# A change to a kernel

A Trainium2 kernel in raw Bass. Each change is traced through the code before it is run; then its result is given, and at the end why.

## The inputs

From the reference program:

~~~python
kernel_name = 'mk_prb_d1_jaxref_r8_1775c2'
~~~

The reference program's inputs, by name, type and shape:

~~~text
L0_attn_hidden_states: float32 [8, 256, 128]
L0_attn_Wq: float32 [128, 128]
L0_attn_Wf: float32 [128, 128]
L0_attn_Wi: float32 [128, 128]
L0_attn_g_weight: float32 [128]
L0_attn_Wo: float32 [128, 128]
L0_ffn_centroids: float32 [8, 128]
L0_ffn_Wp: float32 [128, 128]
L0_ffn_bp: float32 [128]
L0_ffn_W1: float32 [8, 128, 512]
L0_ffn_b1: float32 [8, 512]
L0_ffn_W2: float32 [8, 512, 128]
L0_ffn_b2: float32 [8, 128]
~~~

## The kernel

This version passes the check below. Parts that the changes do not touch are left out, as marked.

~~~python
from contextlib import ExitStack
import numpy as np
import concourse.bass as bass
from concourse import mybir
F32 = mybir.dt.float32
F32R = mybir.dt.float32r
I32 = mybir.dt.int32
U32 = mybir.dt.uint32
ALU = mybir.AluOpType
ACT = mybir.ActivationFunctionType
AX = mybir.AxisListType
P = 128
def gla_and_routed_experts(
    nc: bass.Bass,
    x_in: bass.AP,
    wq_in: bass.AP,
    wf_in: bass.AP,
    wi_in: bass.AP,
    gw_in: bass.AP,
    wo_in: bass.AP,
    cent_in: bass.AP,
    wp_in: bass.AP,
# ... lines 23 to 28 left out
):
    BATCH, T, D = x_in.shape
    H = 8
    DK = D // H
    E, _, F = w1_in.shape
    N = BATCH * T
    NB = N // P
    GB = 2
    G = BATCH // GB
    GT = GB * T
    BPG = GT // P
    TOPK = 2
    TILES = (N * TOPK + E * (P - 1)) // P
    FC = F // P
    RING = 4
    TP = T + 2
    LN_EPS = RMS_EPS = 1e-5
    MAX_NORM, BALL_EPS, NORM_CAP = 0.95, 1e-7, 0.99
    ARG_MIN = float(np.float32(1.0) + np.float32(BALL_EPS))
    FAR = 1e30
    RSQRT_GUESS = float(0x5F3759DF)
    NEWTON = 3
    RMS_STEPS = 3 + 3 * NEWTON
    RANK_AT = 6
    QSCALE = float(DK) ** -0.5
    assert D == P and GT == 512 and F == 512 and TILES == 39 and DK * H == D
    ROWS_OUT = TOPK * N
    xs_dram = nc.dram_tensor("rows_by_expert", (TILES * P, D + 1), F32).ap()
    ys_dram = nc.dram_tensor("expert_rows_out", (ROWS_OUT, D), F32).ap()
    with ExitStack() as ctx:
        def sb(name, shape, dt=F32):
            return ctx.enter_context(nc.sbuf_tensor(name, shape, dt))
        def sem(name):
            return ctx.enter_context(nc.semaphore(name))
        bank = [ctx.enter_context(nc.psum_tensor(f"bank{i}", [P, 512], F32)) for i in range(8)]
        x_sb = sb("x_sb", [P, NB, D])
        xn = sb("xn", [P, NB, D + 1])
        xn_t = sb("xn_t", [P, G, GT])
        acc = x_sb
# ... lines 68 to 72 left out
        wq = sb("wq", [P, D])
        wf = sb("wf", [P, D])
        wi = sb("wi", [P, D])
        wp = sb("wp", [P, D])
# ... lines 77 to 79 left out
        bp = sb("bp", [P, 1])
# ... lines 81 to 86 left out
        ones = sb("ones", [P, P])
        before = sb("before", [P, P])
# ... lines 89 to 96 left out
        q_t = sb("q_t", [P, G, GT])
        gate = sb("gate", [P, BATCH, TP])
        v_t = sb("v_t", [P, BATCH, TP + 1])
# ... lines 100 to 102 left out
        sig_q = sb("sig_q", [P, 2, GT])
# ... lines 104 to 109 left out
        xp_t = sb("xp_t", [P, 2, GT])
        xp_sq = sb("xp_sq", [P, 2, GT])
# ... lines 112 to 117 left out
        c_n2 = sb("c_n2", [P, E])
# ... lines 119 to 126 left out
        weight = sb("weight", [P, TOPK, NB])
# ... lines 128 to 145 left out
        y_rows = sb("y_rows", [P, TOPK, NB, D])
# ... lines 147 to 152 left out
        s_const = sem("s_const")
# ... lines 154 to 159 left out
        s_pp = sem("s_pp")
        s_fp = sem("s_fp")
        s_ip = sem("s_ip")
        s_qp = sem("s_qp")
        s_xp = sem("s_xp")
        s_rp = sem("s_rp")
        s_gate = sem("s_gate")
        s_v = sem("s_v")
        s_sigq = sem("s_sigq")
        s_q = sem("s_q")
        s_dvf = sem("s_dvf")
        s_dvh = sem("s_dvh")
        s_dvl = sem("s_dvl")
        s_spread = sem("s_spread")
        s_gwo = sem("s_gwo")
        s_cp = sem("s_cp")
        s_cpt = sem("s_cpt")
        s_cpe = sem("s_cpe")
        s_route = sem("s_route")
        s_rank = sem("s_rank")
# ... lines 180 to 187 left out
        s_qv = sem("s_qv")
        s_ot = sem("s_ot")
        s_osq = sem("s_osq")
        s_att = sem("s_att")
        s_rms = sem("s_rms")
        s_acc = sem("s_acc")
# ... lines 194 to 197 left out
        s_b1 = sem("s_b1")
# ... lines 199 to 206 left out
        s_yb = sem("s_yb")
        s_ys = [sem(f"s_ys{i}") for i in range(RING)]
        s_yg = [sem(f"s_yg{g}") for g in range(G)]
        s_fin = sem("s_fin")
        s_out = sem("s_out")
        x_rows = x_in.rearrange("b t d -> (b t) d").rearrange("(n p) d -> p n d", p=P)
        out_rows = out.rearrange("b t d -> (b t) d").rearrange("(n p) d -> p n d", p=P)
        LAG = 3
        ROUNDS = (TILES - LAG) // RING
# ... lines 216 to 219 left out
        def _(sp):
            sp.dma_start(cent[:], cent_in).then_inc(s_cent, 16)
            for g in range(G):
                sp.dma_start(x_sb[:, g * BPG:(g + 1) * BPG, :], x_rows[:, g * BPG:(g + 1) * BPG, :]).then_inc(s_x[g], 16)
                if g == 0:
                    sp.dma_start(b1_rows[:], b1_in.rearrange("e (c p) -> (e c) p", p=P)).then_inc(s_b1in, 16)
                    sp.dma_start(wp[:], wp_in).then_inc(s_wproj, 16)
                    sp.dma_start(wf[:], wf_in).then_inc(s_wproj, 16)
                    sp.dma_start(wi[:], wi_in).then_inc(s_wproj, 16)
                    sp.dma_start(wq[:], wq_in).then_inc(s_wproj, 16)
                    sp.dma_start(bp[:], bp_in.rearrange("(p o) -> p o", o=1)).then_inc(s_wproj, 16)
            sp.wait_ge(s_zero, 1)
            sp.dma_start(xs_dram.rearrange("(n p) d -> p n d", p=P),
                         no_rows[:].unsqueeze(1).to_broadcast([P, TILES, D + 1])).then_inc(s_zfill, 16)
            sp.dma_start(wo[:], wo_in).then_inc(s_wo, 16)
            sp.dma_start(gw[:], gw_in.rearrange("(p o) -> p o", o=1)).then_inc(s_wo, 16)
            sp.dma_start(w1[:], w1_in.rearrange("e d f -> d e f")).then_inc(s_wexp, 16)
            sp.dma_start(w2[:].rearrange("p e (c d) -> p e c d", c=FC),
                         w2_in.rearrange("e (c p) d -> p e c d", p=P)).then_inc(s_wexp, 16)
            sp.dma_start(b2[:].rearrange("p e f -> p (e f)"),
                         b2_in.rearrange("e f -> (e f)").partition_broadcast(P)).then_inc(s_wexp, 16)
            def load_rows(t, u):
                sp.dma_start(xs[u][:], xs_dram[bass.ds(t * P, P), :]).then_inc(s_xs[u], 16)
            sp.wait_ge(s_sent, 16 * TOPK * NB)
            for t in range(RING):
                load_rows(t, t)
            with sp.Fori(1, ROUNDS) as i:
                for u in range(RING):
                    t = RING * i + u
                    sp.wait_ge(s_tr, t - RING + 1)
                    sp.wait_ge(s_place, t - RING + 1)
                    load_rows(t, u)
            for t in range(RING * ROUNDS, TILES):
                sp.wait_ge(s_tr, t - RING + 1)
                sp.wait_ge(s_place, t - RING + 1)
                load_rows(t, t % RING)
            for u in range(RING):
                sp.wait_ge(s_ys[u], 16 * len(range(u, TILES, RING)))
            ys_rows = ys_dram.rearrange("(k n p) d -> p k n d", k=TOPK, p=P)
            for g in range(G):
                for k in range(TOPK):
                    sp.dma_start(y_rows[:, k, g * BPG:(g + 1) * BPG, :], ys_rows[:, k, g * BPG:(g + 1) * BPG, :]).then_inc(s_yg[g], 16)
            for g in range(G):
                sp.wait_ge(s_fin, g + 1)
                sp.dma_start(out_rows[:, g * BPG:(g + 1) * BPG, :], acc[:, g * BPG:(g + 1) * BPG, :]).then_inc(s_out, 16)
            sp.wait_ge(s_out, 16 * G)
        @block.gpsimd
        def _(pool):
            step = [0]
            def link(ins):
                step[0] += 1
                ins.then_inc(s_const, 1)
                pool.wait_ge(s_const, step[0])
            nc.gpsimd.memset(ones[:], 1.0).then_inc(s_const, 1)
            step[0] += 1
            link(nc.gpsimd.memset(ident[:], 0.0))
            link(nc.gpsimd.affine_select(out=ident[:], in_=ident[:], compare_op=ALU.not_equal, fill=1.0,
                                         base=0, pattern=[[-1, P]], channel_multiplier=1))
            link(nc.gpsimd.memset(no_rows[:, 0:D], 0.0))
            nc.gpsimd.memset(no_rows[:, D:D + 1].bitcast(I32), ROWS_OUT).then_inc(s_zero, 1)
            link(nc.gpsimd.affine_select(out=before[:], in_=ones[:], compare_op=ALU.is_gt, fill=0.0,
                                         base=0, pattern=[[1, P]], channel_multiplier=-1))
            link(nc.gpsimd.iota(iota_e[:], [[1, E]], base=0, channel_multiplier=0, allow_small_or_imprecise_dtypes=True))
            link(nc.gpsimd.iota(iota_e8[:], [[1, E]], base=E, channel_multiplier=0, allow_small_or_imprecise_dtypes=True))
            link(nc.gpsimd.iota(tile_row[:], [[P, TILES]], base=0, channel_multiplier=0, allow_small_or_imprecise_dtypes=True))
            link(nc.gpsimd.memset(not_first[:], 1.0))
            link(nc.gpsimd.memset(not_first[:, :, 0], 0.0))
            link(nc.gpsimd.memset(v_t[:, :, 0:1], 0.0))
            link(nc.gpsimd.memset(v_t[:, :, T + 1:TP + 1], 0.0))
            link(nc.gpsimd.memset(gate[:, :, 0:1], 0.0))
            link(nc.gpsimd.memset(gate[:, :, T + 1:TP], 0.0))
            ho = head_ones[:].rearrange("p (h d) -> p h d", h=H)
            link(nc.gpsimd.affine_select(out=ho, in_=ones[:].rearrange("p (h d) -> p h d", h=H), compare_op=ALU.is_ge,
                                         fill=0.0, base=0, pattern=[[-DK, H], [0, DK]], channel_multiplier=1))
# ... lines 294 to 304 left out
            for g in range(G):
                bs = slice(g * GB, (g + 1) * GB)
                pool.wait_ge(s_v, g + 1)
                nc.gpsimd.tensor_tensor(dv_f[:, g % 2], v_t[:, bs, 0:TP], v_t[:, bs, 1:TP + 1], ALU.subtract).then_inc(s_dvf, 1)
                pool.wait_ge(s_dvf, g + 1)
                pool.wait_ge(s_dvh, g + 1)
                nc.gpsimd.tensor_tensor(dv_lo[:, bs, :], dv_f[:, g % 2], dv_hi[:, bs, :].bitcast(F32), ALU.subtract).then_inc(s_dvl, 1)
            pool.wait_ge(s_xn, G)
            for k in range(TOPK):
                if k > 0:
                    pool.wait_ge(s_sent, 16 * k * NB)
                nc.gpsimd.iota(xn[:, :, D].bitcast(I32), [[P, NB]], base=k * N, channel_multiplier=1).then_inc(s_ids, 1)
                pool.wait_ge(s_ids, k + 1)
                if k == 0:
                    pool.wait_ge(s_pos, 1)
                    pool.wait_ge(s_zfill, 16)
                for n in range(NB):
                    nc.gpsimd.indirect_dma_start(
                        out=xs_dram, out_offset=bass.IndirectOffsetOnAxis(ap=pos[:, k, n:n + 1], axis=0),
                        in_=xn[:, n, :], in_offset=None).then_inc(s_sent, 16)
            last_row = pool.alloc_register("last_row")
            limit = pool.alloc_register("limit")
            pool.reg_mov(last_row, ROWS_OUT - 1)
            def return_rows(t, u):
                pool.wait_ge(s_yb, t + 1)
                pool.reg_add(limit, last_row, 0)
                nc.gpsimd.indirect_dma_start(
                    out=ys_dram, out_offset=bass.IndirectOffsetOnAxis(ap=place_y[u][:, 0:1], axis=0),
                    in_=yb[u][:], in_offset=None, bounds_check=pool.snap(limit, min_val=0, max_val=ROWS_OUT - 1), oob_is_err=False).then_inc(s_ys[u], 16)
            with pool.Fori(0, ROUNDS) as i:
                for u in range(RING):
                    return_rows(RING * i + u, u)
            for t in range(RING * ROUNDS, TILES):
                return_rows(t, t % RING)
        IDENT, CONSTS = 3, 19
        @block.scalar
        def _(act):
            for g in range(G):
                bs = slice(g * GB, (g + 1) * GB)
                act.wait_ge(s_xtp, g + 1)
                nc.scalar.copy(xn_t[:, g, :], bank[g % 2][:]).then_inc(s_xnt, 1)
                act.wait_ge(s_wproj, 16 * 5)
                act.wait_ge(s_pp, g + 1)
                if g >= 2:
                    act.wait_ge(s_rp, g - 1)
                nc.scalar.activation(xp_t[:, g % 2], bank[2][:], ACT.Identity, bias=bp[:, 0:1])
                nc.scalar.activation(xp_sq[:, g % 2], bank[2][:], ACT.Square, bias=bp[:, 0:1]).then_inc(s_xp, 1)
                act.wait_ge(s_fp, g + 1)
                if g == 0:
                    act.wait_ge(s_const, CONSTS)
                nc.scalar.activation(gate[:, bs, 1:T + 1], bank[3][:].rearrange("p (b t) -> p b t", b=GB),
                                     ACT.Sigmoid).then_inc(s_gate, 1)
                act.wait_ge(s_ip, g + 1)
                nc.scalar.copy(v_t[:, bs, 1:T + 1], bank[4][:].rearrange("p (b t) -> p b t", b=GB)).then_inc(s_v, 1)
                act.wait_ge(s_qp, g + 1)
                if g >= 2:
                    act.wait_ge(s_q, g - 1)
                nc.scalar.activation(sig_q[:, g % 2], bank[5][:], ACT.Sigmoid).then_inc(s_sigq, 1)
                act.wait_ge(s_dvf, g + 1)
                nc.scalar.copy(dv_hi[:, bs, :], dv_f[:, g % 2]).then_inc(s_dvh, 1)
            act.wait_ge(s_const, CONSTS)
            nc.scalar.copy(spread[:], spread_f).then_inc(s_spread, 1)
            act.wait_ge(s_wo, 32)
            nc.scalar.activation(gwo[:], wo[:], ACT.Copy, scale=gw[:, 0:1]).then_inc(s_gwo, 1)
            def attention(g):
                act.wait_ge(s_ot, g + 1)
                nc.scalar.activation(o_sq[:], o_t[:], ACT.Square).then_inc(s_osq, 1)
            def turn(s, u):
                act.wait_ge(s_tr, s + 1)
                nc.scalar.copy(xs_t[u % 2][:], bank[4 + u % 2][:, 0:P]).then_inc(s_xst, 1)
            def gelu(t, u):
                act.wait_ge(s_hb, t + 1)
                nc.scalar.activation(hg[u], hb[u % 2][:], ACT.Gelu).then_inc(s_hg, 1)
            attention(0)
            with act.Fori(1, G - 1) as g:
                attention(g)
            turn(0, 0)
            turn(1, 1)
            gelu(0, 0)
            act.wait_ge(s_l1, 1)
            turn(2, 2)
            gelu(1, 1)
            def steps(i):
                for u in range(RING):
                    s = RING * i + LAG + u
                    act.wait_ge(s_l1, s - 1)
                    turn(s, (LAG + u) % RING)
                    if not isinstance(s, int) or s > 4:
                        act.wait_ge(s_l2, s - 4)
                    gelu(s - 1, (LAG + u - 1) % RING)
            steps(0)
            with act.Fori(1, ROUNDS) as i:
                steps(i)
            act.wait_ge(s_l2, TILES - 4)
            gelu(TILES - 1, (TILES - 1) % RING)
            attention(G - 1)
        @block.tensor
        def _(pe):
            pe.wait_ge(s_const, IDENT)
            def turn_group(g):
                pe.wait_ge(s_xn, g + 1)
                if g >= 2:
                    pe.wait_ge(s_xnt, g - 1)
                for j in range(BPG):
                    last = nc.tensor.transpose(bank[g % 2][:, j * P:(j + 1) * P], xn[:, g * BPG + j, 0:D], ident[:])
                last.then_inc(s_xtp, 1)
            pe.wait_ge(s_cp, 1)
            nc.tensor.transpose(bank[6][:, 0:E], cent_p[:], ident[0:E, 0:E]).then_inc(s_cpe, 1)
            turn_group(0)
            pe.wait_ge(s_cpt, 1)
            nc.tensor.matmul(bank[6][:, E:2 * E], ones[:], cp_sq[:], start=True, stop=True).then_inc(s_cpe, 1)
            pe.wait_ge(s_b1in, 16)
            nc.tensor.transpose(bank[6][:, 2 * E:2 * E + E * FC], b1_rows[:], ident[0:E * FC, 0:E * FC]).then_inc(s_b1t, 1)
            pe.wait_ge(s_wproj, 16 * 5)
            for g in range(G):
                pe.wait_ge(s_xnt, g + 1)
                for w, b, done, used in ((wp, 2, s_pp, s_xp), (wf, 3, s_fp, s_gate), (wi, 4, s_ip, s_v), (wq, 5, s_qp, s_q)):
                    if g >= 1:
                        pe.wait_ge(used, g)
                    nc.tensor.matmul(bank[b][:], w[:], xn_t[:, g, :], start=True, stop=True).then_inc(done, 1)
                if g + 1 < G:
                    turn_group(g + 1)
                pe.wait_ge(s_xp, g + 1)
                for j in range(BPG):
                    c = (g * BPG + j) * 2 * E
                    nc.tensor.matmul(bank[7][:, c:c + E], xp_t[:, g % 2, j * P:(j + 1) * P], cp_t[:], start=True, stop=True)
                    last = nc.tensor.matmul(bank[7][:, c + E:c + E + 1], xp_sq[:, g % 2, j * P:(j + 1) * P],
                                            ones[:, 0:1], start=True, stop=True)
                last.then_inc(s_rp, 1)
            def ranks():
                pe.wait_ge(s_route, 1)
                chosen = r_big[9][:].rearrange("p n e -> p (n e)")
                nc.tensor.matmul(bank[6][:, 0:NB * E], before[:], chosen, start=True, stop=True)
                nc.tensor.matmul(bank[6][:, NB * E:2 * NB * E], ones[:], chosen, start=True, stop=True).then_inc(s_rank, 1)
            def spread_v(g, j):
                for b in range(GB):
                    rows = [d[:, bass.ds(g * GB + b, 1), :].rearrange("p o t -> p (o t)") for d in (dv_hi, dv_lo)]
                    ps = bank[2 * (j % 2) + b][:, 0:TP]
                    nc.tensor.matmul(ps, spread[:, j, :], rows[0], start=True, stop=False)
                    last = nc.tensor.matmul(ps, spread[:, j, :], rows[1], start=False, stop=True)
                last.then_inc(s_vb, 1)
            def project():
                for j in range(BPG):
                    nc.tensor.matmul(bank[6][:, j:j + 1], o_sq[:, j * P:(j + 1) * P], ones[:, 0:1], start=True, stop=True)
                for j in range(BPG):
                    last = nc.tensor.matmul(bank[7][:, j * D:(j + 1) * D], o_t[:, j * P:(j + 1) * P], gwo[:],
                                            start=True, stop=True)
                last.then_inc(s_att, 1)
            def attention(g, first, last):
                spread_v(g, 1)
                nc.tensor.matmul(bank[5][:], head_ones[:], q_t[:, bass.ds(g, 1), :].rearrange("p o t -> p (o t)"),
                                 start=True, stop=True).then_inc(s_qsum, 1)
                for j in range(DK):
                    if j + 2 < DK:
                        pe.wait_ge(s_scan, GB * (g * DK + j + 1))
                        spread_v(g, j + 2)
                    elif j + 2 == DK and not last:
                        pe.wait_ge(s_scan, GB * (g * DK + j + 1))
                        spread_v(g + 1, 0)
                    pe.wait_ge(s_qs, g * DK + j + 1)
                    if j == 0 and not first:
                        pe.wait_ge(s_ot, g)
                    nc.tensor.matmul(bank[4][:], gather[:, j, :], qstate[:, j % 2], start=(j == 0),
                                     stop=(j == DK - 1)).then_inc(s_red, 1)
                    if j == 1 and not first and not last:
                        pe.wait_ge(s_osq, g)
                        project()
                    if j == RANK_AT and first:
                        ranks()
                pe.wait_ge(s_scan, GB * (g + 1) * DK)
            pe.wait_ge(s_const, CONSTS)
            pe.wait_ge(s_q, G)
            pe.wait_ge(s_dvl, G)
            pe.wait_ge(s_spread, 1)
            pe.wait_ge(s_gwo, 1)
            pe.wait_ge(s_b1, 1)
            spread_v(0, 0)
            attention(0, True, False)
            pe.wait_ge(s_pos, 1)
            with pe.Fori(1, G - 1) as g:
                attention(g, False, False)
            pe.wait_ge(s_osq, G - 1)
            project()
            def turn(s, u):
                nc.tensor.transpose(bank[4 + u % 2][:, 0:P], xs[u][:, 0:D], ident[:]).then_inc(s_tr, 1)
            def layer1(t, u):
                pe.wait_ge(s_xst, t + 1)
                pe.wait_ge(s_w1, t + 1)
                for c in range(FC):
                    last = nc.tensor.matmul(bank[2 + u % 2][:, c * P:(c + 1) * P], w1_now[u % 2][:, c * P:(c + 1) * P],
                                            xs_t[u % 2][:], start=True, stop=True)
                last.then_inc(s_l1, 1)
            def layer2(t, u, e):
                pe.wait_ge(s_hg, t + 1)
                for c in range(FC):
                    last = nc.tensor.matmul(bank[6 + u % 2][:, 0:D], hg[u][:, c * P:(c + 1) * P],
                                            w2[:, bass.ds(e, 1), c * D:(c + 1) * D].rearrange("p o f -> p (o f)"),
                                            start=(c == 0), stop=(c == FC - 1))
                last.then_inc(s_l2, 1)
            def experts(t, n):
                regs = [pe.alloc_register(f"expert_{k}_{next(serial)}") for k in range(n)]
                pe.load(regs, own[0:1, bass.ds(t, n)])
                return [pe.snap(r, min_val=0, max_val=E - 1) for r in regs]
            pe.wait_ge(s_wexp, 48)
            pe.wait_ge(s_own, 1)
            pe.wait_ge(s_acc, G - 1)
            for t in range(2):
                pe.wait_ge(s_xs[t], 16)
                turn(t, t)
            layer1(0, 0)
            pe.wait_ge(s_xst, 1)
            pe.wait_ge(s_xs[2], 16)
            turn(2, 2)
            layer1(1, 1)
            def steps(i):
                ex = experts(RING * i, RING)
                for u in range(RING):
                    s = RING * i + LAG + u
                    a, b, c = (LAG + u) % RING, (LAG + u - 1) % RING, u
                    pe.wait_ge(s_xs[a], 16 * (i + (LAG + u) // RING + 1))
                    pe.wait_ge(s_xst, s - 1)
                    turn(s, a)
                    pe.wait_ge(s_hb, s - 2)
                    layer1(s - 1, b)
                    if not isinstance(s, int) or s > 4:
                        pe.wait_ge(s_yb, s - 4)
                    layer2(s - 3, c, ex[u])
            steps(0)
            with pe.Fori(1, ROUNDS) as i:
                steps(i)
            ex = experts(TILES - 3, 3)
# ... lines 536 to 541 left out
            attention(G - 1, False, True)
            pe.wait_ge(s_osq, G)
            project()
        @block.vector
        def _(dve):
            chain = [0]
            def link(ins):
                chain[0] += 1
                ins.then_inc(s_dve, 1)
                dve.wait_ge(s_dve, chain[0])
            V = nc.vector
            def rsqrt(y, x, t):
                yield V.tensor_scalar(t.bitcast(I32), x.bitcast(I32), 1, None, ALU.logical_shift_right)
                yield V.tensor_scalar(y.bitcast(I32), t.bitcast(I32), -1.0, RSQRT_GUESS, ALU.mult, ALU.add)
                for _ in range(NEWTON):
                    yield V.tensor_tensor(t, y, y, ALU.mult)
                    yield V.scalar_tensor_tensor(out=t, in0=t, scalar=-0.5, in1=x, op0=ALU.mult, op1=ALU.mult)
                    yield V.scalar_tensor_tensor(out=y, in0=t, scalar=1.5, in1=y, op0=ALU.add, op1=ALU.mult)
            def layernorm(first, last):
                for g in range(first, last):
                    dve.wait_ge(s_x[g], 16)
                    for n in range(g * BPG, (g + 1) * BPG):
                        ins = V.bn_stats(stats[:, n, :], x_sb[:, n, :])
                ns = slice(first * BPG, last * BPG)
                link(ins)
                for n in range(first * BPG, last * BPG):
                    ins = V.bn_aggr(mean_var[:, n, :], stats[:, n, :])
                link(ins)
                link(V.tensor_scalar(var[:, ns], mean_var[:, ns, 1], LN_EPS, None, ALU.add))
                for ins in rsqrt(rstd[:, ns], var[:, ns], halves[:, ns]):
                    link(ins)
                for g in range(first, last):
                    for n in range(g * BPG, (g + 1) * BPG):
                        ins = V.tensor_scalar(xn[:, n, 0:D], x_sb[:, n, :], mean_var[:, n, 0:1], rstd[:, n:n + 1],
                                              ALU.subtract, ALU.mult)
                    ins.then_inc(s_xn, 1)
            dve.wait_ge(s_cent, 16)
            link(V.tensor_tensor(cent_sq[:], cent[:], cent[:], ALU.mult))
# ... lines 580 to 582 left out
            link(V.tensor_scalar(cent_s[:, 3:4], cent_s[:, 2:3], MAX_NORM, 1.0, ALU.mult, ALU.min))
            V.tensor_scalar(cent_p[:], cent[:], cent_s[:, 3:4], None, ALU.mult).then_inc(s_cp, 1)
            layernorm(0, 1)
            dve.wait_ge(s_cpe, 1)
            link(V.tensor_copy(cp_t[:], bank[6][:, 0:E]))
            V.tensor_tensor(cp_sq[:], cp_t[:], cp_t[:], ALU.mult).then_inc(s_cpt, 1)
            layernorm(1, G)
            for g in range(G):
                dve.wait_ge(s_sigq, g + 1)
                V.scalar_tensor_tensor(out=q_t[:, g, :], in0=bank[5][:], scalar=QSCALE, in1=sig_q[:, g % 2],
                                       op0=ALU.mult, op1=ALU.mult).then_inc(s_q, 1)
            dve.wait_ge(s_b1t, 1)
            V.tensor_copy(b1[:].rearrange("p e c -> p (e c)"), bank[6][:, 2 * E:2 * E + E * FC]).then_inc(s_b1, 1)
            dve.wait_ge(s_cpe, 2)
            link(V.tensor_scalar(c_n2[:], bank[6][:, E:2 * E], NORM_CAP, None, ALU.min))
            link(V.tensor_scalar(c_om[:], c_n2[:], -1.0, 1.0, ALU.mult, ALU.add))
            def tok(i):
                return r_tok[i][:].unsqueeze(2).to_broadcast([P, NB, E])
            def exp(a):
                return a[:].unsqueeze(1).to_broadcast([P, NB, E])
            def settled(ins):
                chain[0] += 1
                ins.then_inc(s_dve, 1)
                return chain[0]
            def routing():
# ... lines 608 to 709 left out
                yield
                dve.wait_ge(s_dve, n)
                dve.wait_ge(s_rank, 1)
                rank = bank[6][:, 0:NB * E].rearrange("p (n e) -> p e n", e=E)
                total = bank[6][:, NB * E:2 * NB * E].rearrange("p (n e) -> p e n", e=E)
                n = settled(V.tensor_copy(tot[:], total))
                yield
                dve.wait_ge(s_dve, n)
# ... lines 718 to 725 left out
                SH = P.bit_length() - 1
# ... lines 727 to 763 left out
            def scans(g, j):
                n = g * DK + j
                dve.wait_ge(s_vb, n + 1)
                if not isinstance(n, int) or n >= 4:
                    dve.wait_ge(s_qs, n - 3)
                for b in range(GB):
                    V.tensor_tensor_scan(state[:, j % 4, b, :], gate[:, bass.ds(g * GB + b, 1), :].rearrange("p o t -> p (o t)"),
                                         bank[2 * (j % 2) + b][:, 0:TP], 0.0, ALU.mult, ALU.add).then_inc(s_scan, 1)
            def times_q(g, j):
                n = g * DK + j
                dve.wait_ge(s_scan, GB * (n + 1))
                if not isinstance(n, int) or n >= 2:
                    dve.wait_ge(s_red, n - 1)
                V.tensor_tensor(qstate[:, j % 2].rearrange("p (b t) -> p b t", b=GB), state[:, j % 4, :, 1:T + 1],
                                q_t[:, bass.ds(g, 1), :].rearrange("p o (b t) -> p (o b) t", b=GB),
                                ALU.mult).then_inc(s_qs, 1)
            def finish(g):
                done = RMS_STEPS * g
                dve.wait_ge(s_att, g + 1)
                V.tensor_scalar(rms[:, 0, :], bank[6][:, 0:BPG], 1.0 / D, RMS_EPS, ALU.mult, ALU.add).then_inc(s_rms, 1)
                yield
                dve.wait_ge(s_rms, done + 1)
                for k, ins in enumerate(rsqrt(rms[:, 1, :], rms[:, 0, :], rms[:, 2, :])):
                    ins.then_inc(s_rms, 1)
                    yield
                    dve.wait_ge(s_rms, done + k + 2)
                for j in range(BPG):
                    n = bass.ds(g * BPG + j, 1)
                    ins = V.scalar_tensor_tensor(out=acc[:, n, :].rearrange("p o d -> p (o d)"), in0=bank[7][:, j * D:(j + 1) * D],
                                                 scalar=rms[:, 1, j:j + 1], in1=x_sb[:, n, :].rearrange("p o d -> p (o d)"),
                                                 op0=ALU.mult, op1=ALU.add)
                ins.then_inc(s_acc, 1)
            def attention(g, last, between, start, each):
                for j in range(DK):
                    if j + 1 < DK:
                        scans(g, j + 1)
                    elif not last:
                        scans(g + 1, 0)
                    if j >= start:
                        for _ in range(each):
                            next(between, None)
                    times_q(g, j)
                    if j >= start:
                        for _ in range(each):
                            next(between, None)
                    if j == 1:
                        dve.wait_ge(s_qsum, g + 1)
                        V.tensor_tensor(q_v[:].rearrange("p (b t) -> p b t", b=GB), bank[5][:].rearrange("p (b t) -> p b t", b=GB),
                                        v_t[:, bass.ds(g * GB, GB), 2:T + 2], ALU.mult).then_inc(s_qv, 1)
                for _ in between:
                    pass
                dve.wait_ge(s_red, (g + 1) * DK)
                dve.wait_ge(s_qv, g + 1)
                V.tensor_tensor(o_t[:], bank[4][:], q_v[:], ALU.add).then_inc(s_ot, 1)
            dve.wait_ge(s_gate, G)
            scans(0, 0)
            attention(0, False, routing(), 0, 3)
            with dve.Fori(1, G - 1) as g:
                attention(g, False, finish(g - 1), 2, 1)
            for _ in finish(G - 2):
                pass
            def take_weights(t, u, e):
                V.tensor_copy(w1_now[u % 2][:], w1[:, bass.ds(e, 1), :].rearrange("p o f -> p (o f)")).then_inc(s_w1, 1)
            def take_places(t, u):
                V.tensor_copy(place[u][:], xs[u][:, D:D + 1].bitcast(U32)).then_inc(s_place, 1)
            def bias1(t, u, e):
                dve.wait_ge(s_l1, t + 1)
                V.tensor_tensor(hb[u % 2][:].rearrange("p (c t) -> p c t", c=FC), bank[2 + u % 2][:].rearrange("p (c t) -> p c t", c=FC),
                                b1[:, bass.ds(e, 1), :].rearrange("p o c -> p (o c)").unsqueeze(2).to_broadcast([P, FC, P]),
                                ALU.add).then_inc(s_hb, 1)
            def bias2(t, u, e):
                dve.wait_ge(s_place, t + 1)
                V.tensor_copy(place_y[u][:], place[u][:])
                dve.wait_ge(s_l2, t + 1)
                V.tensor_tensor(yb[u][:], bank[6 + u % 2][:, 0:D], b2[:, bass.ds(e, 1), :].rearrange("p o f -> p (o f)"), ALU.add).then_inc(s_yb, 1)
            def experts(t, n):
                regs = [dve.alloc_register(f"expert_{k}_{next(serial)}") for k in range(n)]
                dve.load(regs, own[0:1, bass.ds(t, n)])
                return [dve.snap(r, min_val=0, max_val=E - 1) for r in regs]
# ... lines 843 to 847 left out
            for t in range(3):
                dve.wait_ge(s_xs[t], 16)
                take_places(t, t)
            bias1(0, 0, ex[0])
            take_weights(2, 2, ex[2])
            bias1(1, 1, ex[1])
            def steps(i):
                ex = experts(RING * i, RING + LAG)
                for u in range(RING):
                    s = RING * i + LAG + u
                    a, b, c = (LAG + u) % RING, (LAG + u - 1) % RING, u
                    dve.wait_ge(s_l1, s - 1)
                    take_weights(s, a, ex[u + LAG])
                    dve.wait_ge(s_hg, s - 2)
                    bias1(s - 1, b, ex[u + LAG - 1])
                    dve.wait_ge(s_xs[a], 16 * (i + (LAG + u) // RING + 1))
                    if not isinstance(s, int) or s > 3:
                        dve.wait_ge(s_yb, s - 3)
                    take_places(s, a)
                    if not isinstance(i, int):
                        dve.wait_ge(s_ys[c], 16 * i)
                    bias2(s - 3, c, ex[u])
# ... lines 870 to 875 left out
            for t in range(TILES - 3, TILES):
                dve.wait_ge(s_ys[t % RING], 16 * (t // RING))
                bias2(t, t % RING, ex[t - TILES + 3])
            attention(G - 1, True, iter(()), DK, 0)
            for _ in finish(G - 1):
                pass
            dve.wait_ge(s_acc, G)
            for g in range(G):
                dve.wait_ge(s_yg[g], 16 * TOPK)
                for k in range(TOPK):
                    for n in range(g * BPG, (g + 1) * BPG):
                        ins = V.scalar_tensor_tensor(out=acc[:, n, :], in0=y_rows[:, k, n, :], scalar=weight[:, k, n:n + 1],
                                                     in1=acc[:, n, :], op0=ALU.mult, op1=ALU.add)
                    if k + 1 < TOPK:
                        link(ins)
                ins.then_inc(s_fin, 1)
_INS = ["L0_attn_hidden_states", "L0_attn_Wq", "L0_attn_Wf", "L0_attn_Wi", "L0_attn_g_weight", "L0_attn_Wo",
        "L0_ffn_centroids", "L0_ffn_Wp", "L0_ffn_bp", "L0_ffn_W1", "L0_ffn_b1", "L0_ffn_W2", "L0_ffn_b2"]
def kernel(**inputs):
    import numpy as _np
    import concourse.bacc as _bacc
    from concourse import mybir as _mybir
    from concourse.bass_utils import run_bass_kernel_spmd as _run
    nc = _bacc.Bacc("TRN2", target_bir_lowering=False, num_devices=1)
    arrays, args = {}, []
    for name in _INS:
        a = _np.ascontiguousarray(inputs[name])
        arrays[f"in_{name}_dram"] = a
        args.append(nc.dram_tensor(f"in_{name}_dram", a.shape, _mybir.dt.from_np(a.dtype), kind="ExternalInput").ap())
    shape = inputs["L0_attn_hidden_states"].shape
    args.append(nc.dram_tensor("out_0_dram", shape, _mybir.dt.float32, kind="ExternalOutput").ap())
    gla_and_routed_experts(nc, *args)
    r = _run(nc, [arrays], core_ids=[0])
    return r.results[0]["out_0_dram"]
~~~

## The check

Each version is built for the chip and then run in the instruction-level simulator with its race detector on. The run must end, and the outputs must be finite and agree with the reference within bounds. A version can fail by a data race, a semaphore race, a deadlock, NaN or inf, wrong values, a read of memory that it has not written, or a refusal by the build. The simulator fills memory that was never written with NaN and refuses most reads of bytes that still belong to an earlier tile. The race detector takes semaphore waits and drains, with what follows from them, as order. Queue order serves between TensorE's matmuls and transposes, except in the row-tile case below; on another engine it does not order a compute instruction's write after an earlier compute instruction's read, whatever the distance. It also counts as data races, when nothing orders them, two engines on one PSUM bank and 32-partition quadrant, reads included; two matmuls from different row tiles of one tiling mode into one bank and quadrant; and two Pool instructions in which different Q7 cores both read or both write the same 16 partitions, the cores being counted from each operand's start partition. A wait on an engine's compute instruction covers its earlier compute instructions. Most reads of SBUF or PSUM bytes last written under another tensor's name are refused, padding included.

## Change 1, to the kernel above

~~~diff
--- before.py
+++ after.py
@@ -207,6 +207,8 @@
         s_yb = sem("s_yb")
         s_ys = [sem(f"s_ys{i}") for i in range(RING)]
         s_yg = [sem(f"s_yg{g}") for g in range(G)]
+        s_ysc = sem("s_ysc")
+        s_ysum = sem("s_ysum")
         s_fin = sem("s_fin")
         s_out = sem("s_out")
         x_rows = x_in.rearrange("b t d -> (b t) d").rearrange("(n p) d -> p n d", p=P)
@@ -260,7 +262,10 @@
                 for k in range(TOPK):
                     sp.dma_start(y_rows[:, k, g * BPG:(g + 1) * BPG, :], ys_rows[:, k, g * BPG:(g + 1) * BPG, :]).then_inc(s_yg[g], 16)
             for g in range(G):
-                sp.wait_ge(s_fin, g + 1)
+                if g < G - 1:
+                    sp.wait_ge(s_fin, g + 1)
+                else:
+                    sp.wait_ge(s_acc, G)
                 sp.dma_start(out_rows[:, g * BPG:(g + 1) * BPG, :], acc[:, g * BPG:(g + 1) * BPG, :]).then_inc(s_out, 16)
             sp.wait_ge(s_out, 16 * G)
         @block.gpsimd
@@ -275,6 +280,10 @@
             link(nc.gpsimd.memset(ident[:], 0.0))
             link(nc.gpsimd.affine_select(out=ident[:], in_=ident[:], compare_op=ALU.not_equal, fill=1.0,
                                          base=0, pattern=[[-1, P]], channel_multiplier=1))
+            link(nc.gpsimd.memset(v_t[:, :, 0:1], 0.0))
+            link(nc.gpsimd.memset(v_t[:, :, T + 1:TP + 1], 0.0))
+            link(nc.gpsimd.memset(gate[:, :, 0:1], 0.0))
+            link(nc.gpsimd.memset(gate[:, :, T + 1:TP], 0.0))
             link(nc.gpsimd.memset(no_rows[:, 0:D], 0.0))
             nc.gpsimd.memset(no_rows[:, D:D + 1].bitcast(I32), ROWS_OUT).then_inc(s_zero, 1)
             link(nc.gpsimd.affine_select(out=before[:], in_=ones[:], compare_op=ALU.is_gt, fill=0.0,
@@ -284,10 +293,6 @@
             link(nc.gpsimd.iota(tile_row[:], [[P, TILES]], base=0, channel_multiplier=0, allow_small_or_imprecise_dtypes=True))
             link(nc.gpsimd.memset(not_first[:], 1.0))
             link(nc.gpsimd.memset(not_first[:, :, 0], 0.0))
-            link(nc.gpsimd.memset(v_t[:, :, 0:1], 0.0))
-            link(nc.gpsimd.memset(v_t[:, :, T + 1:TP + 1], 0.0))
-            link(nc.gpsimd.memset(gate[:, :, 0:1], 0.0))
-            link(nc.gpsimd.memset(gate[:, :, T + 1:TP], 0.0))
             ho = head_ones[:].rearrange("p (h d) -> p h d", h=H)
             link(nc.gpsimd.affine_select(out=ho, in_=ones[:].rearrange("p (h d) -> p h d", h=H), compare_op=ALU.is_ge,
                                          fill=0.0, base=0, pattern=[[-DK, H], [0, DK]], channel_multiplier=1))
@@ -336,32 +341,47 @@
                     return_rows(RING * i + u, u)
             for t in range(RING * ROUNDS, TILES):
                 return_rows(t, t % RING)
-        IDENT, CONSTS = 3, 19
+            pool.wait_ge(s_acc, G - 1)
+            for g in range(G):
+                ns = slice(g * BPG, (g + 1) * BPG)
+                pool.wait_ge(s_ysc, g + 1)
+                nc.gpsimd.tensor_tensor(y_rows[:, 0, ns, :], y_rows[:, 0, ns, :], y_rows[:, 1, ns, :], ALU.add).then_inc(s_ysum, 1)
+                pool.wait_ge(s_ysum, g + 1)
+                nc.gpsimd.tensor_tensor(acc[:, ns, :], acc[:, ns, :], y_rows[:, 0, ns, :], ALU.add).then_inc(s_fin, 1)
+        IDENT, EDGES, CONSTS = 3, 7, 19
+        PP_BANK = (2, 3, 2, 3)
+        F_I_Q_BANKS = ((3, 4, 5),) + ((6, 6, 6),) * (G - 1)
         @block.scalar
         def _(act):
-            for g in range(G):
-                bs = slice(g * GB, (g + 1) * GB)
+            def routing_projection(g):
                 act.wait_ge(s_xtp, g + 1)
                 nc.scalar.copy(xn_t[:, g, :], bank[g % 2][:]).then_inc(s_xnt, 1)
                 act.wait_ge(s_wproj, 16 * 5)
                 act.wait_ge(s_pp, g + 1)
                 if g >= 2:
                     act.wait_ge(s_rp, g - 1)
-                nc.scalar.activation(xp_t[:, g % 2], bank[2][:], ACT.Identity, bias=bp[:, 0:1])
-                nc.scalar.activation(xp_sq[:, g % 2], bank[2][:], ACT.Square, bias=bp[:, 0:1]).then_inc(s_xp, 1)
+                nc.scalar.activation(xp_t[:, g % 2], bank[PP_BANK[g]][:], ACT.Identity, bias=bp[:, 0:1])
+                nc.scalar.activation(xp_sq[:, g % 2], bank[PP_BANK[g]][:], ACT.Square, bias=bp[:, 0:1]).then_inc(s_xp, 1)
+            def attention_projections(g):
+                bs = slice(g * GB, (g + 1) * GB)
+                b_f, b_i, b_q = F_I_Q_BANKS[g]
                 act.wait_ge(s_fp, g + 1)
                 if g == 0:
-                    act.wait_ge(s_const, CONSTS)
-                nc.scalar.activation(gate[:, bs, 1:T + 1], bank[3][:].rearrange("p (b t) -> p b t", b=GB),
+                    act.wait_ge(s_const, EDGES)
+                nc.scalar.activation(gate[:, bs, 1:T + 1], bank[b_f][:].rearrange("p (b t) -> p b t", b=GB),
                                      ACT.Sigmoid).then_inc(s_gate, 1)
                 act.wait_ge(s_ip, g + 1)
-                nc.scalar.copy(v_t[:, bs, 1:T + 1], bank[4][:].rearrange("p (b t) -> p b t", b=GB)).then_inc(s_v, 1)
+                nc.scalar.copy(v_t[:, bs, 1:T + 1], bank[b_i][:].rearrange("p (b t) -> p b t", b=GB)).then_inc(s_v, 1)
                 act.wait_ge(s_qp, g + 1)
                 if g >= 2:
                     act.wait_ge(s_q, g - 1)
-                nc.scalar.activation(sig_q[:, g % 2], bank[5][:], ACT.Sigmoid).then_inc(s_sigq, 1)
+                nc.scalar.activation(sig_q[:, g % 2], bank[b_q][:], ACT.Sigmoid).then_inc(s_sigq, 1)
                 act.wait_ge(s_dvf, g + 1)
                 nc.scalar.copy(dv_hi[:, bs, :], dv_f[:, g % 2]).then_inc(s_dvh, 1)
+            routing_projection(0)
+            attention_projections(0)
+            for g in range(1, G):
+                routing_projection(g)
             act.wait_ge(s_const, CONSTS)
             nc.scalar.copy(spread[:], spread_f).then_inc(s_spread, 1)
             act.wait_ge(s_wo, 32)
@@ -375,6 +395,8 @@
             def gelu(t, u):
                 act.wait_ge(s_hb, t + 1)
                 nc.scalar.activation(hg[u], hb[u % 2][:], ACT.Gelu).then_inc(s_hg, 1)
+            for g in range(1, G):
+                attention_projections(g)
             attention(0)
             with act.Fori(1, G - 1) as g:
                 attention(g)
@@ -397,6 +419,12 @@
                 steps(i)
             act.wait_ge(s_l2, TILES - 4)
             gelu(TILES - 1, (TILES - 1) % RING)
+            for g in range(G):
+                act.wait_ge(s_yg[g], 16 * TOPK)
+                for k in range(TOPK):
+                    for n in range(g * BPG, (g + 1) * BPG):
+                        last = nc.scalar.activation(y_rows[:, k, n, :], y_rows[:, k, n, :], ACT.Copy, scale=weight[:, k, n:n + 1])
+                last.then_inc(s_ysc, 1)
             attention(G - 1)
         @block.tensor
         def _(pe):
@@ -418,10 +446,14 @@
             pe.wait_ge(s_wproj, 16 * 5)
             for g in range(G):
                 pe.wait_ge(s_xnt, g + 1)
-                for w, b, done, used in ((wp, 2, s_pp, s_xp), (wf, 3, s_fp, s_gate), (wi, 4, s_ip, s_v), (wq, 5, s_qp, s_q)):
-                    if g >= 1:
-                        pe.wait_ge(used, g)
-                    nc.tensor.matmul(bank[b][:], w[:], xn_t[:, g, :], start=True, stop=True).then_inc(done, 1)
+                if g == 1:
+                    pe.wait_ge(s_gate, 1)
+                if g >= 2:
+                    pe.wait_ge(s_xp, g - 1)
+                nc.tensor.matmul(bank[PP_BANK[g]][:], wp[:], xn_t[:, g, :], start=True, stop=True).then_inc(s_pp, 1)
+                if g == 0:
+                    for w, b, done in zip((wf, wi, wq), F_I_Q_BANKS[0], (s_fp, s_ip, s_qp)):
+                        nc.tensor.matmul(bank[b][:], w[:], xn_t[:, 0, :], start=True, stop=True).then_inc(done, 1)
                 if g + 1 < G:
                     turn_group(g + 1)
                 pe.wait_ge(s_xp, g + 1)
@@ -431,11 +463,20 @@
                     last = nc.tensor.matmul(bank[7][:, c + E:c + E + 1], xp_sq[:, g % 2, j * P:(j + 1) * P],
                                             ones[:, 0:1], start=True, stop=True)
                 last.then_inc(s_rp, 1)
+            def projections():
+                pe.wait_ge(s_b1, 1)
+                for g in range(1, G):
+                    for w, b, done, used, n in zip((wf, wi, wq), F_I_Q_BANKS[g], (s_fp, s_ip, s_qp), (s_q, s_gate, s_v), (g, g + 1, g + 1)):
+                        if g > 1 or used is not s_q:
+                            pe.wait_ge(used, n)
+                        nc.tensor.matmul(bank[b][:], w[:], xn_t[:, g, :], start=True, stop=True).then_inc(done, 1)
+                        yield
             def ranks():
                 pe.wait_ge(s_route, 1)
+                pe.wait_ge(s_qv, 1)
                 chosen = r_big[9][:].rearrange("p n e -> p (n e)")
-                nc.tensor.matmul(bank[6][:, 0:NB * E], before[:], chosen, start=True, stop=True)
-                nc.tensor.matmul(bank[6][:, NB * E:2 * NB * E], ones[:], chosen, start=True, stop=True).then_inc(s_rank, 1)
+                nc.tensor.matmul(bank[5][:, 0:NB * E], before[:], chosen, start=True, stop=True)
+                nc.tensor.matmul(bank[5][:, NB * E:2 * NB * E], ones[:], chosen, start=True, stop=True).then_inc(s_rank, 1)
             def spread_v(g, j):
                 for b in range(GB):
                     rows = [d[:, bass.ds(g * GB + b, 1), :].rearrange("p o t -> p (o t)") for d in (dv_hi, dv_lo)]
@@ -450,6 +491,7 @@
                     last = nc.tensor.matmul(bank[7][:, j * D:(j + 1) * D], o_t[:, j * P:(j + 1) * P], gwo[:],
                                             start=True, stop=True)
                 last.then_inc(s_att, 1)
+            later = projections()
             def attention(g, first, last):
                 spread_v(g, 1)
                 nc.tensor.matmul(bank[5][:], head_ones[:], q_t[:, bass.ds(g, 1), :].rearrange("p o t -> p (o t)"),
@@ -459,6 +501,8 @@
                         pe.wait_ge(s_scan, GB * (g * DK + j + 1))
                         spread_v(g, j + 2)
                     elif j + 2 == DK and not last:
+                        if first:
+                            pe.wait_ge(s_dvl, G)
                         pe.wait_ge(s_scan, GB * (g * DK + j + 1))
                         spread_v(g + 1, 0)
                     pe.wait_ge(s_qs, g * DK + j + 1)
@@ -469,22 +513,23 @@
                     if j == 1 and not first and not last:
                         pe.wait_ge(s_osq, g)
                         project()
+                    if first:
+                        next(later, None)
                     if j == RANK_AT and first:
                         ranks()
                 pe.wait_ge(s_scan, GB * (g + 1) * DK)
             pe.wait_ge(s_const, CONSTS)
-            pe.wait_ge(s_q, G)
-            pe.wait_ge(s_dvl, G)
+            pe.wait_ge(s_xp, G)
+            pe.wait_ge(s_q, 1)
+            pe.wait_ge(s_dvl, 1)
             pe.wait_ge(s_spread, 1)
-            pe.wait_ge(s_gwo, 1)
-            pe.wait_ge(s_b1, 1)
             spread_v(0, 0)
             attention(0, True, False)
             pe.wait_ge(s_pos, 1)
+            pe.wait_ge(s_q, G)
+            pe.wait_ge(s_gwo, 1)
             with pe.Fori(1, G - 1) as g:
                 attention(g, False, False)
-            pe.wait_ge(s_osq, G - 1)
-            project()
             def turn(s, u):
                 nc.tensor.transpose(bank[4 + u % 2][:, 0:P], xs[u][:, 0:D], ident[:]).then_inc(s_tr, 1)
             def layer1(t, u):
@@ -507,10 +552,12 @@
                 return [pe.snap(r, min_val=0, max_val=E - 1) for r in regs]
             pe.wait_ge(s_wexp, 48)
             pe.wait_ge(s_own, 1)
-            pe.wait_ge(s_acc, G - 1)
+            pe.wait_ge(s_ot, G - 1)
             for t in range(2):
                 pe.wait_ge(s_xs[t], 16)
                 turn(t, t)
+            pe.wait_ge(s_osq, G - 1)
+            project()
             layer1(0, 0)
             pe.wait_ge(s_xst, 1)
             pe.wait_ge(s_xs[2], 16)
@@ -529,6 +576,7 @@
                     if not isinstance(s, int) or s > 4:
                         pe.wait_ge(s_yb, s - 4)
                     layer2(s - 3, c, ex[u])
+            pe.wait_ge(s_acc, G - 1)
             steps(0)
             with pe.Fori(1, ROUNDS) as i:
                 steps(i)
@@ -587,14 +635,15 @@
             link(V.tensor_copy(cp_t[:], bank[6][:, 0:E]))
             V.tensor_tensor(cp_sq[:], cp_t[:], cp_t[:], ALU.mult).then_inc(s_cpt, 1)
             layernorm(1, G)
-            for g in range(G):
+            def queries(g):
                 dve.wait_ge(s_sigq, g + 1)
-                V.scalar_tensor_tensor(out=q_t[:, g, :], in0=bank[5][:], scalar=QSCALE, in1=sig_q[:, g % 2],
+                V.scalar_tensor_tensor(out=q_t[:, g, :], in0=bank[F_I_Q_BANKS[g][2]][:], scalar=QSCALE, in1=sig_q[:, g % 2],
                                        op0=ALU.mult, op1=ALU.mult).then_inc(s_q, 1)
+            queries(0)
+            dve.wait_ge(s_cpe, 2)
+            link(V.tensor_scalar(c_n2[:], bank[6][:, E:2 * E], NORM_CAP, None, ALU.min))
             dve.wait_ge(s_b1t, 1)
             V.tensor_copy(b1[:].rearrange("p e c -> p (e c)"), bank[6][:, 2 * E:2 * E + E * FC]).then_inc(s_b1, 1)
-            dve.wait_ge(s_cpe, 2)
-            link(V.tensor_scalar(c_n2[:], bank[6][:, E:2 * E], NORM_CAP, None, ALU.min))
             link(V.tensor_scalar(c_om[:], c_n2[:], -1.0, 1.0, ALU.mult, ALU.add))
             def tok(i):
                 return r_tok[i][:].unsqueeze(2).to_broadcast([P, NB, E])
@@ -710,8 +759,8 @@
                 yield
                 dve.wait_ge(s_dve, n)
                 dve.wait_ge(s_rank, 1)
-                rank = bank[6][:, 0:NB * E].rearrange("p (n e) -> p e n", e=E)
-                total = bank[6][:, NB * E:2 * NB * E].rearrange("p (n e) -> p e n", e=E)
+                rank = bank[5][:, 0:NB * E].rearrange("p (n e) -> p e n", e=E)
+                total = bank[5][:, NB * E:2 * NB * E].rearrange("p (n e) -> p e n", e=E)
                 n = settled(V.tensor_copy(tot[:], total))
                 yield
                 dve.wait_ge(s_dve, n)
@@ -793,16 +842,20 @@
                                                  scalar=rms[:, 1, j:j + 1], in1=x_sb[:, n, :].rearrange("p o d -> p (o d)"),
                                                  op0=ALU.mult, op1=ALU.add)
                 ins.then_inc(s_acc, 1)
-            def attention(g, last, between, start, each):
+            def attention(g, first, last, between, start, each):
                 for j in range(DK):
                     if j + 1 < DK:
                         scans(g, j + 1)
                     elif not last:
+                        if first:
+                            dve.wait_ge(s_gate, G)
                         scans(g + 1, 0)
                     if j >= start:
                         for _ in range(each):
                             next(between, None)
                     times_q(g, j)
+                    if first and j % 3 == 0 and 0 < j < 3 * G:
+                        queries(j // 3)
                     if j >= start:
                         for _ in range(each):
                             next(between, None)
@@ -815,13 +868,11 @@
                 dve.wait_ge(s_red, (g + 1) * DK)
                 dve.wait_ge(s_qv, g + 1)
                 V.tensor_tensor(o_t[:], bank[4][:], q_v[:], ALU.add).then_inc(s_ot, 1)
-            dve.wait_ge(s_gate, G)
+            dve.wait_ge(s_gate, 1)
             scans(0, 0)
-            attention(0, False, routing(), 0, 3)
+            attention(0, True, False, routing(), 0, 3)
             with dve.Fori(1, G - 1) as g:
-                attention(g, False, finish(g - 1), 2, 1)
-            for _ in finish(G - 2):
-                pass
+                attention(g, False, False, finish(g - 1), 2, 1)
             def take_weights(t, u, e):
                 V.tensor_copy(w1_now[u % 2][:], w1[:, bass.ds(e, 1), :].rearrange("p o f -> p (o f)")).then_inc(s_w1, 1)
             def take_places(t, u):
@@ -848,6 +899,8 @@
             for t in range(3):
                 dve.wait_ge(s_xs[t], 16)
                 take_places(t, t)
+            for _ in finish(G - 2):
+                pass
             bias1(0, 0, ex[0])
             take_weights(2, 2, ex[2])
             bias1(1, 1, ex[1])
@@ -876,19 +929,10 @@
             for t in range(TILES - 3, TILES):
                 dve.wait_ge(s_ys[t % RING], 16 * (t // RING))
                 bias2(t, t % RING, ex[t - TILES + 3])
-            attention(G - 1, True, iter(()), DK, 0)
+            attention(G - 1, False, True, iter(()), DK, 0)
+            dve.wait_ge(s_fin, G)
             for _ in finish(G - 1):
                 pass
-            dve.wait_ge(s_acc, G)
-            for g in range(G):
-                dve.wait_ge(s_yg[g], 16 * TOPK)
-                for k in range(TOPK):
-                    for n in range(g * BPG, (g + 1) * BPG):
-                        ins = V.scalar_tensor_tensor(out=acc[:, n, :], in0=y_rows[:, k, n, :], scalar=weight[:, k, n:n + 1],
-                                                     in1=acc[:, n, :], op0=ALU.mult, op1=ALU.add)
-                    if k + 1 < TOPK:
-                        link(ins)
-                ins.then_inc(s_fin, 1)
 _INS = ["L0_attn_hidden_states", "L0_attn_Wq", "L0_attn_Wf", "L0_attn_Wi", "L0_attn_g_weight", "L0_attn_Wo",
         "L0_ffn_centroids", "L0_ffn_Wp", "L0_ffn_bp", "L0_ffn_W1", "L0_ffn_b1", "L0_ffn_W2", "L0_ffn_b2"]
 def kernel(**inputs):
~~~

### Trace

1. Hunks in order.
- New semaphores `s_ysc`, `s_ysum`.
- SP's last output DMA waits `s_acc` G, the others `s_fin`.
- Pool: the four edge memsets of `v_t`/`gate` move up after `ident`.
- Pool tail: adds into `y_rows[:,0]` and `acc`, incrementing `s_ysum`, `s_fin`. Constants `EDGES=7`, `PP_BANK`, `F_I_Q_BANKS`.
- ACT: projections are split, g=1..3 after `gwo`; `y_rows` is scaled at the end.
- PE: routing projections use banks 2/3, f/i/q for g>=1 use bank 6 through generator `later`, `ranks` moves to bank 5, start waits are thinned, `project()` for g=2 follows two turns, the `s_acc` wait moves before `steps(0)`.
- DVE: `queries(g)` is split, `c_n2` comes before `b1`, rank reads use bank 5, `finish(G-2)` moves, the final combine goes.

2. Sizes. GT=512 and GB=2 give T=256. The four-entry `PP_BANK`, with TILES=39, fits G=4, NB=16, E=8: (4096+1016)//128=39. NB*E=128, so ranks take 256 columns of a bank. DK=16.

3. `s_const`: ones 1, ident 2 and 3, edges 4 to 7. EDGES=7 matches, and each link waits its own count. The total stays 19, since lines only moved.

4. Does DVE lose its order after the other Pool constants? `s_gate` 1 now implies only 7. But `scans(0, 0)` waits `s_vb` 1 before any `next(between)`, and PE issues that spread after `pe.wait_ge(s_const, CONSTS)`. Routing's iotas are therefore covered. The same wait covers PE's routing matmuls in bank 7.

5. Early PSUM. PE g=0 writes banks 2, 3, 4, 5. g=1 writes bank 3 after `s_gate` 1, the sigmoid's read of it. g=2 writes bank 2 after `s_xp` 1, g=3 bank 3 after `s_xp` 2. `spread_v(0,1)` writes banks 2 and 3 after `pe.wait_ge(s_xp, G)`. Banks 0 and 1 were read by the `xn_t` copies, and PE waited `s_xnt` 4. Bank 5 is rewritten by the qsum matmul after `s_q` 1, which follows both the ACT and DVE reads. Bank 4 is rewritten after `s_dvl` 1, which follows Pool's wait on `s_v` 1.

6. Is `c_n2` a bank conflict? It now waits `s_cpe` 2 only, while PE's b1 transpose also writes bank 6 (columns 16 to 47) with increment `s_b1t`, waited later. DVE has already run `queries(0)`, which waits `s_sigq` 1. ACT produced that after `s_qp` 1, and PE's q matmul stands behind the transpose. The Trainium skill (TensorE) says matmuls complete in program order, and the check counts a wait as covering earlier instructions. The transpose is complete before `c_n2` reads.

7. Projections in bank 6. The first `next` waits `s_b1` 1; `c_n2` is earlier on DVE and linked. Trips:
- j=0: f1, no `s_q` wait, `s_fp` 2.
- j=1: i1 after `s_gate` 2.
- j=2: q1 after `s_v` 2.
- j=3: f2 after `s_q` 2.
- j=4, 5: i2, q2 after `s_gate` 3, `s_v` 3.
- j=6: f3 after `s_q` 3.
- j=7, 8: i3, q3 after `s_gate` 4, `s_v` 4.

Each wait is for the reader of the value just overwritten. `queries` reads after `s_sigq`, so ACT and DVE do not read bank 6 together. `project()` in the loop follows `s_q` 4.

8. Deadlock in step 7? DVE at j=3 issues `times_q` (`s_qs` 4), then `queries(1)`, needing `s_qp` 2 from PE j=2. PE j=3 needs `s_qs` 4 then `s_q` 2, both delivered. At j=6 PE needs `s_qs` 7, then `s_q` 3, then `s_route`. `queries(2)` directly follows `times_q(0,6)`, before the next routing pieces. A DVE `s_rank` wait placed where the earlier code could pass it, after `s_qs` 7, also falls after `queries(2)`. At j=9 `queries(3)` needs q3 from PE j=8. ACT's `s_q` g-1 waits are 1 and 2, already met. ACT's `s_dvf` g+1 needs Pool, which needs `s_v` g+1 and `s_dvh` g, both earlier on ACT. No cycle.

9. Spreads of g=1: at PE j=14, `s_dvl` 4 is waited before `spread_v(1,0)`; at DVE j=15, `s_gate` 4 before `scans(1,0)`. `q_v` for g=1 reads `v_t` after `s_qsum` 2, behind PE's `s_dvl` 4. `q_t[0]` written by DVE is read by `times_q` after `s_vb`, itself behind PE's `s_q` 1. `q_t` of later groups is read behind later `s_scan` waits.

10. Ranks in bank 5. Previous content is qsum, read by `q_v` at DVE j=1; `s_qv` 1 is waited. The next writer is qsum of g=1, after `s_pos` 1. `pos` depends on the ranks, and `total` is copied into `tot` earlier. The lines forming `pos` are left out, but nothing printed reads bank 5 later for ranks.

11. Moved project. PE waits `s_ot` 3 before turns into banks 4 and 5; the `o_t` add and the earlier `q_v` read are covered. `finish(1)` is drained before `s_ot` 3, so banks 6 and 7 are free for `project()`. DVE does `take_places` 0 to 2, needing only SP loads, then `finish(2)` on `s_att` 3. PE needs `s_xs[0]`, `s_xs[1]` and `s_osq` 3, which ACT gives before `turn(0,0)`. `layer1` uses banks 2 and 3, behind the final `s_scan` wait. `layer2` first touches banks 6 and 7 in `steps(0)`, after `s_acc` 3. `take_weights` for tiles 0 and 1 is in left-out lines the diff does not alter, ahead of the moved `finish`. `s_gwo` is still waited before the first `project`.

12. Tail. ACT waits `s_yg[g]` 32, scales 8 slices in place with a `[P,1]` fp32 scale, and increments `s_ysc` on the last. `weight` comes from routing, drained before `s_ot` 1, which ACT waited. Pool waits `s_ysc` g+1, adds, waits `s_ysum` g+1, then adds to `acc`. All operands are SBUF fp32 from partition 0, legal for Pool, with each core on its own partitions.

13. Does Pool touch `x_sb` group 3 too early or twice? `s_acc` 3 follows all layernorm reads and `finish` 0 to 2. For group 3 Pool stores x+y. DVE waits `s_fin` 4, then `finish(3)` adds the normalised attention, giving the same sum. SP stores group 3 on `s_acc` 4 and the others on `s_fin` g+1, with no later writer.

14. Tail cycle? ACT's scaling stands before its `attention(3)`, needs `s_yg` only, and that needs the expert tiles. DVE posts `s_ot` 4 before waiting `s_fin` 4; Pool needs ACT's scaling and `s_acc` 3. Then ACT gives `s_osq` 4, PE projects, DVE finishes. No cycle.

15. Weighing. Every moved access has a named wait chain. The riskiest is `c_n2` reading bank 6 beside the b1 transpose, closed by `dve.wait_ge(s_sigq, g + 1)` in `queries(0)`. Next is the bank 6 rotation, closed by the `used` waits. Remaining doubt lies in left-out lines such as views behind `hg` and `spread_f`. The forecast is a pass.

Verdict before the run: it passes the check (chance of passing: 88 in 100).

### Result

The version passed the check.

## Why change 1 passed

A near version deadlocked:

~~~text
DeadlockException: Deadlock detected!
simulate(): machine quiescent with 12 timeline(s) still parked — deadlock:
  Core 0: DVE waits for PE, PE waits for DVE.
  The program has branches, so an instruction said to be still to come may never run.
  Core 0: DVE is stuck at I-2039 (TensorCopy, kernel.py:763): s_rank (Sem134) is 0 and must be >= 1. PE I-790 (Matmult, kernel.py:479) would add 1, but comes 3 instructions after I-786, where PE is stuck.
  Core 0: PE is stuck at I-786 (Matmult, kernel.py:511): s_qs (Sem140) is 9 and must be >= 10. DVE I-2044 (TensorTensor, kernel.py:825) would add 1, but comes 3 instructions after I-2039, where DVE is stuck; 38 more instructions would add to it.
[cut]
~~~

From that version to this one:

~~~diff
--- before.py
+++ after.py
@@ -50,5 +50,5 @@
     NEWTON = 3
     RMS_STEPS = 3 + 3 * NEWTON
-    RANK_AT = 9
+    RANK_AT = 6
     QSCALE = float(DK) ** -0.5
     assert D == P and GT == 512 and F == 512 and TILES == 39 and DK * H == D
@@ -474,8 +474,8 @@
             def ranks():
                 pe.wait_ge(s_route, 1)
-                pe.wait_ge(s_q, G)
+                pe.wait_ge(s_qv, 1)
                 chosen = r_big[9][:].rearrange("p n e -> p (n e)")
-                nc.tensor.matmul(bank[6][:, 0:NB * E], before[:], chosen, start=True, stop=True)
-                nc.tensor.matmul(bank[6][:, NB * E:2 * NB * E], ones[:], chosen, start=True, stop=True).then_inc(s_rank, 1)
+                nc.tensor.matmul(bank[5][:, 0:NB * E], before[:], chosen, start=True, stop=True)
+                nc.tensor.matmul(bank[5][:, NB * E:2 * NB * E], ones[:], chosen, start=True, stop=True).then_inc(s_rank, 1)
             def spread_v(g, j):
                 for b in range(GB):
@@ -527,4 +527,5 @@
             attention(0, True, False)
             pe.wait_ge(s_pos, 1)
+            pe.wait_ge(s_q, G)
             pe.wait_ge(s_gwo, 1)
             with pe.Fori(1, G - 1) as g:
@@ -759,6 +760,6 @@
                 dve.wait_ge(s_dve, n)
                 dve.wait_ge(s_rank, 1)
-                rank = bank[6][:, 0:NB * E].rearrange("p (n e) -> p e n", e=E)
-                total = bank[6][:, NB * E:2 * NB * E].rearrange("p (n e) -> p e n", e=E)
+                rank = bank[5][:, 0:NB * E].rearrange("p (n e) -> p e n", e=E)
+                total = bank[5][:, NB * E:2 * NB * E].rearrange("p (n e) -> p e n", e=E)
                 n = settled(V.tensor_copy(tot[:], total))
                 yield
~~~

The near version broke in the loop between PE and DVE around the ranks. DVE runs routing pieces between its `times_q` calls, and one of them blocks on `dve.wait_ge(s_rank, 1)`. PE must therefore reach `ranks()` using only what DVE posts before that piece.

In the near version, `RANK_AT = 9` put `ranks()` behind the j=9 gather matmul, which needs `s_qs` 10. The message shows DVE at the `s_rank` wait with `s_qs` at 9: each waits for the other.

`RANK_AT = 6` needs `s_qs` 7, `s_route` 1 and, through the projection generator, `s_q` 3. `queries(2)` posts `s_q` 3 right after `times_q(0, 6)`, before the blocked piece.

The bank had to move as well. Bank 6 carries projections until PE's j=8, and the near `pe.wait_ge(s_q, G)` needs `queries(3)`, which DVE issues only after `times_q(0, 9)`. With `RANK_AT = 6` alone, that wait would likely still close a cycle (not run). Bank 5 is free once `q_v` has read it, hence `pe.wait_ge(s_qv, 1)`, posted at DVE's j=1. The `s_q` G wait now stands after `attention(0, True, False)`.

The rule comes from the code and the message: a wait must not depend on an instruction queued behind the wait it releases.

On a chip. No chip run of this version is shown, and a pass in the simulator leaves that open.

The trace in hindsight. The forecast was right. Step 8 decided it: PE at j=6 needs `s_qs` 7, `s_q` 3 and `s_route`, and `queries(2)` precedes the rank wait. Steps 7 and 10 close the two banks. The trace ranked the `c_n2` read of bank 6 as riskiest, while the near run failed at the rank placement. Step 8 took the place of the `s_rank` wait from the earlier code's behaviour and did not show when `s_route` is posted. DVE needs it posted before `scans(0, 9)`, whose spread PE issues at j=7, after `ranks()`; the pass settles that. Step 10 on later bank 5 readers, and step 11 on the first `take_weights`, rested on left-out lines, also settled for the simulator.

To carry over. When matmuls are interleaved into another engine's loop, check for each blocking wait that the producer's queue reaches its increment using only semaphores posted before that wait, including waits added to protect a shared PSUM bank.
